# A change to a kernel

A Trainium2 kernel in raw Bass. Each change is traced through the code before it is run; then its result is given, and at the end why.

## The inputs

From the reference program:

~~~python
kernel_name = 'mk_recurrent_d2_jaxref_r8_d5fcc0'
~~~

The reference program's inputs, by name, type and shape:

~~~text
L0_attn_x: float32 [8, 256, 128]
L0_attn_W_in: float32 [256, 128]
L0_attn_W_conv: float32 [128, 1, 4]
L0_attn_b_conv: float32 [128]
L0_attn_W_xproj: float32 [32, 128]
L0_attn_W_dt: float32 [128, 128]
L0_attn_b_dt: float32 [128]
L0_attn_A_log: float32 [128, 16]
L0_attn_ln_gamma: float32 [128]
L0_attn_ln_beta: float32 [128]
L0_attn_W_out: float32 [128, 128]
L0_attn_b_out: float32 [128]
L0_ffn_Wr: float32 [128, 8]
L0_ffn_br: float32 [8]
L0_ffn_ln_g: float32 [128]
L0_ffn_ln_b: float32 [128]
L0_ffn_W1: float32 [8, 128, 512]
L0_ffn_b1: float32 [8, 512]
L0_ffn_W2: float32 [8, 512, 128]
L0_ffn_b2: float32 [8, 128]
L1_attn_in_proj_w: float32 [512, 128]
L1_attn_conv_w: float32 [256, 1, 4]
L1_attn_conv_b: float32 [256]
L1_attn_x_proj_w: float32 [192, 64]
L1_attn_dt_proj_w: float32 [256, 16]
L1_attn_dt_proj_b: float32 [256]
L1_attn_A_log: float32 [256, 16]
L1_attn_Dskip: float32 [256]
L1_attn_out_proj_w: float32 [128, 256]
L1_ffn_w_router: float32 [128, 8]
L1_ffn_w_gating: float32 [128, 8]
L1_ffn_w_gate: float32 [8, 128, 512]
L1_ffn_w_up: float32 [8, 128, 512]
L1_ffn_w_down: float32 [8, 512, 128]
~~~

## The kernel

This version passes the check below. Parts that the changes do not touch are left out, as marked.

~~~python
import concourse.bass as bass
from concourse import mybir
from contextlib import ExitStack
F32 = mybir.dt.float32
F32R = mybir.dt.float32r
ALU = mybir.AluOpType
ACT = mybir.ActivationFunctionType
AXX = mybir.AxisListType.X
B, L, D = 8, 256, 128
NB = 2
T = NB * L
PAIRS = B // NB
TT = T // 128
E, FT = 8, 4
UNITS = E * FT
N = 16
KC = 4
J1 = 2
C1 = J1 * N
Y_BANK, OUT_BANK, HID_BANK, DRIVE_BANK, UP_BANK, DX_BANK, HEAD_BANK = 0, 1, 2, 4, 5, 6, 7
RING = 4
SIX = 6
HIDS = 2
ROWS = 4
# ... lines 25 to 63 left out
CHUNKS1 = [c if c < 8 else c - 1 for c in range(C1)]
# ... lines 65 to 72 left out
PRODS = 2
LAST_GROUPS = [list(range(k, k + 4)) for k in range(0, 28, 4)] + [[28, 29], [30], [31]]
LAST_OF = {c: n for n, group in enumerate(LAST_GROUPS) for c in group}
LAST_SUM_AT = [max(CHUNKS1[group[-1]] + (4 if len(group) > 1 else 3), LATE + 1) for group in LAST_GROUPS]
LAST_Y = [LAST_OF[N * m + N - 1] + 1 for m in range(J1)]
FINISH_Y0 = CHUNKS1[N - 1] + SUM_LAG1 + 1
# ... lines 79 to 84 left out
DVE_LATE0 = {0: "y", 3: "yn1 yn2", 5: "shift", 7: "ynT", 9: "s gated"}
# ... lines 86 to 107 left out
for group in GROUPS0:
    free = range(RING_Y if len(group) == 1 else RING_Y - 1)
    PRODUCT_OF.append(min(free, key=lambda k: max([n for n, at in enumerate(PRODUCT_OF) if at == k], default=-1)))
def added(n):
    return sum(1 for group in GROUPS0[:n + 1] if len(group) > 1)
# ... lines 113 to 117 left out
    earlier = [n for n in range(min(g, PAIRS * N)) if CB_OF[n] == (CB_OF[g] if g < PAIRS * N else g - PAIRS * N)]
    return earlier[-1] if earlier else None
def cb_use(g):
    return CB_OF[:g + 1].count(CB_OF[g])
EARLY = dict(ident=128, vec0=V0_COLS, w_in0=2 * D, w_r0=E, w_dt0=D, w_row0=96, vec1=V1_COLS)
LATER = dict(w_out0=D, w_in1=2 * J1 * 128, w_r1=2 * E, w_row1=J1 * 96, w_out1=J1 * D)
SETUP_DVE = 16
def now(slots, u):
    if isinstance(slots, dict):
        return slots.get(u, "").split()
    return [c for c, at in enumerate(slots) if at == u]
def steps(slots):
    return " ".join(slots.values()).split()
# ... lines 131 to 133 left out
def pair_tail(own, last, s):
    i, u = divmod(s, UNITS)
    found = [(i, name) for name in now(last, u)] if i == PAIRS - 1 else []
    return ([(i - 1, name) for name in now(own, u + UNITS)] if i > 0 else []) + found
# ... lines 138 to 148 left out
    at, bank = STREAM.index(item), stream_bank(item)
    earlier = [k for k in items if stream_bank(k) == bank and STREAM.index(k) < at]
    return earlier[-1] if earlier else None
def added_last(c):
    return sum(1 for group in LAST_GROUPS for k in group[1:] if k < c)
def mixture_bank(i):
    return OUT_BANK if i == PAIRS - 1 else HEAD_BANK
# ... lines 156 to 160 left out
def freed(k, pair):
# ... lines 162 to 166 left out
    return max(n for n in range(UNITS) if PLACE[n] == PLACE[k]) + 1 - UNITS
class Signal:
    def __init__(self, sem, per0, per1, start):
        self.sem, self.per0, self.per1, self.start = sem, per0, per1, start
    def at0(self, i, n):
        return i * self.per0 + n + self.start
    def at1(self, i, n):
        return i * self.per1 + n + self.start + PAIRS * self.per0
class Chain:
    def __init__(self, eng, sem):
        self.eng, self.sem, self.n = eng, sem, 0
    def __call__(self, ins):
        self.n += 1
        ins.then_inc(self.sem, 1)
        self.eng.wait_ge(self.sem, self.n)
def build(nc, x, out, x1, crow, cwrow, sorted_in, sorted_out, w):
    ctx = ExitStack()
    with ctx:
        sb = lambda name, shape, dt=F32: ctx.enter_context(nc.sbuf_tensor(name, shape, dt))
# ... lines 186 to 188 left out
        def sig(name, per0=1, per1=1, start=1):
            signals.append(Signal(ctx.enter_context(nc.semaphore(name)), per0, per1, start))
            return signals[-1]
        bank = [ctx.enter_context(nc.psum_tensor(f"bank{k}", [128, 512], F32)) for k in range(8)]
# ... lines 193 to 199 left out
        ident, vec0, vec1, w_in0, w_r0, w_dt0, w_row0 = (part[n] for n in ("ident", "vec0", "vec1", "w_in0", "w_r0", "w_dt0", "w_row0"))
# ... lines 201 to 203 left out
        wh = sb("wh", [128, E, FT * 128], F32R)
        wl = sb("wl", [128, E, FT * 128], F32R)
        wd = sb("wd", [128, UNITS, D])
        wu = sb("wu", [128, E, FT * 128])
        xw = sb("xw", [128, 2, T])
        stage = xw
        negA0, negA1 = sb("negA0", [128, N]), sb("negA1", [128, J1 * N])
        half, ones = sb("half", [128, TT]), sb("ones", [128, 1])
        ones128, top_row = sb("ones128", [128, 128]), sb("top_row", [128, 128])
        warm = sb("warm", [128, 1])
        idle = sb("idle", [128, 1])
        xt, xn = sb("xt", [128, TT, D]), sb("xn", [128, TT, D])
        XNP = sb("XNP", [128, NB, KC - 1 + L])
        XNT = XNP[:, :, KC - 1:]
        def xn_tile(k):
            at = KC - 1 + 128 * (k % (L // 128))
            return XNP[:, k // (L // 128), at:at + 128]
# ... lines 221 to 251 left out
        CB = sb("CB", [128, ROWS, 2, T])
        decay, state = sb("decay", [128, SIX, T]), sb("state", [128, RING, T])
        drive = bank[DRIVE_BANK][:, :]
        product = sb("product", [128, PRODS + 1, T])
        addend = product[:, PRODS, :]
        xd, szm = sb("xd", [128, J1, T]), sb("szm", [128, J1, T])
        cwb = sb("cwb", [128, CWR, T])
        sg, hid = sb("sg", [128, SIX, T]), sb("hid", [128, 2, T])
# ... lines 260 to 276 left out
        xr, so = sb("xr", [128, TT, D]), sb("so", [128, TT, D])
        yn = so
        yfT = sb("yfT", [128, T])
        g = tg = tiles(yfT[:, :])
        no_first = product[:, 0, 0:NT * E]
# ... lines 282 to 289 left out
        zero_ready, zero_in = sig("zero_ready", start=0), sig("zero_in", start=0)
# ... lines 291 to 301 left out
        setup_act, setup_dve = sig("setup_act", start=0), sig("setup_dve", start=0)
        dve_step, pool_step, act_step = (ctx.enter_context(nc.semaphore(n)) for n in ("dve_step", "pool_step", "act_step"))
        x_in, r_in, x_out = sig("x_in", 0, 16, 0), sig("r_in", 16, 16, 0), sig("x_out", 16, 16, 0)
        rows_out = [sig("rows_out0", 32, 32), sig("rows_out1", 0, 32)]
        cb_in = [sig(f"cb_in{k}", 0, 32 * (C1 // ROWS), 0) for k in range(ROWS)]
# ... lines 307 to 313 left out
        head_read = sig("head_read", len(BANK0), len(BANK1))
# ... lines 315 to 319 left out
        xh_ready, xl_ready, xr_ready = sig("xh_ready", 0, 1), sig("xl_ready", 0, 1), sig("xr_ready", 0, 1)
        delta_ready, dx_ready = sig("delta_ready", 1, J1), sig("dx_ready", 1, J1)
        kept_ready = sig("kept_ready", 0, 1)
        drive_ready, decay_ready = sig("drive_ready", N, C1), sig("decay_ready", N, C1)
        state_ready, state_used = sig("state_ready", N, C1), sig("state_used", N, C1)
        product_ready = sig("product_ready", 0, 0)
        last_ready = sig("last_ready", 0, 0, 0)
        group_ready, summed = sig("group_ready", 0, J1), sig("summed", 0, 0)
        hid_ps, hid_ready, down_done = sig("hid_ps", 0, UNITS), sig("hid_ready", 0, UNITS, 2), sig("down_done", 0, UNITS, 2)
        xw_ready, silu_ready, up_ps = sig("xw_ready", 0, E), sig("silu_ready", 0, UNITS, 2), sig("up_ps", 0, UNITS, FT + 1)
        yfT_ready, yf_ps, tg_ready, g_ready = sig("yfT_ready", 0, 1), sig("yf_ps", 0, 1), sig("tg_ready"), sig("g_ready", 1, 1, 2)
        yT_ready, y_ps, yn_ready, ynT_ps, ynT_ready = sig("yT_ready", 1, J1), sig("y_ps", 1, 0), sig("yn_ready", 1, 0), sig("ynT_ps", 1, 0), sig("ynT_ready", 1, 0)
        tshift_ready = sig("tshift_ready", 1, 0, 0)
        tvar_ready, trstd_ready = sig("tvar_ready", 1, 0), sig("trstd_ready", 1, 0)
        yz_ready = sig("yz_ready", 0, J1)
        s_ps, s_read, gated, out_ready = sig("s_ps"), sig("s_read", 1, 0), sig("gated"), sig("out_ready")
# ... lines 336 to 338 left out
        def so_tile(i):
            return tiles(wu[:, i, :]) if i < 2 else so[:, :, :]
        def tail_bank(i):
            return bank[Y_BANK if i == PAIRS - 1 else UP_BANK]
        def cb_pair(g):
            k = CB_OF[g]
            return CB[:, k, :, :] if k < ROWS else cwb[:, :, :] if k == ROWS else szm[:, :, :]
# ... lines 346 to 357 left out
        def in1(i):
            return lambda signal, n: signal.at1(i, n)
        def extra_bank(j, name):
            return bank[BANK_OF10[name] if first_pair(j) else stream_bank(name)][:, :]
        def head_bank(j, name):
            return bank[BANK_OF10[name] if first_pair(j) else HEAD_BANK]
# ... lines 364 to 372 left out
        def _(sp):
# ... lines 374 to 380 left out
            def load_wd(e):
                sp.dma_start(wd[:, FT * e:FT * e + FT, :], w["Wd"][e].rearrange("(f p) d -> p f d", p=128)).then_inc(wd_in[e].sem, 16)
# ... lines 383 to 388 left out
            def load_cb0(g):
                if g % N == 0:
                    sp.wait_ge(rows_out[0].sem, rows_out[0].at0(g // N, 32))
                if cb_before(g) is not None:
                    sp.wait_ge(state_used.sem, state_used.at0(0, cb_before(g) + 1))
                src = crow[(g // N) % 2, 0, g % N:g % N + 1, :, :].rearrange("n k t -> n (k t)")
                sp.dma_start(cb_pair(g).rearrange("p k t -> p (k t)"), src.to_broadcast((128, 2 * T))).then_inc(cb0_in[CB_OF[g]].sem, 16)
            def load_cb1(j, c):
                if c % N == 0:
                    sp.wait_ge(rows_out[c // N].sem, rows_out[c // N].at1(j, 32))
                if j == 0 and c < ROWS:
                    sp.wait_ge(state_used.sem, state_used.at0(0, cb_before(PAIRS * N + c) + 1))
                else:
                    sp.wait_ge(state_used.sem, state_used.at1(j, c - ROWS + 1))
                m, n = c // N, c % N
                for h in range(2):
                    src = crow[j % 2, m, N * h + n:N * h + n + 1, :, :].rearrange("n k t -> n (k t)")
                    dst = CB[64 * h:64 * h + 64, c % ROWS, :, :].rearrange("p k t -> p (k t)")
                    sp.dma_start(dst, src.to_broadcast((64, 2 * T))).then_inc(cb_in[c % ROWS].sem, 16)
            def send_rows(j, layer, m):
                sp.wait_ge(*(use0(head_read, j, "row") if layer == 0 else use1(head_read, j, f"row{m}")))
# ... lines 410 to 424 left out
            def load_cw(j, e):
                if j == 0 and e == 0:
                    sp.wait_ge(state_used.sem, state_used.at0(0, max(g for g in range(PAIRS * N) if CB_OF[g] == ROWS) + 1))
# ... lines 428 to 433 left out
            def send_cw(j):
                sp.wait_ge(*use1(head_read, j, "cwT"))
                sp.dma_start(cwrow[j % 2, :, :], cwT[:, :]).then_inc(cw_out.sem, 16)
            def send_out(i, layer):
                at = out_ready.at0 if layer == 0 else out_ready.at1
                sp.wait_ge(out_ready.sem, at(i, 1))
                sp.dma_start(tokens(x1 if layer == 0 else out, i), so_tile(i) if layer == 0 else so[:, :, :]).then_inc(x_out.sem, 16)
            def load_residual(i, layer):
                at = out_ready.at0 if layer == 0 else out_ready.at1
                sp.wait_ge(out_ready.sem, at(i, 0))
                sp.dma_start(xr[:, :, :], tokens(x if layer == 0 else x1, i)).then_inc(r_in.sem, 16)
# ... lines 445 to 450 left out
            sp.wait_ge(zero_ready.sem, zero_ready.at0(0, 1))
# ... lines 452 to 537 left out
        def _(dve):
            v = nc.vector
            step = Chain(dve, dve_step)
            def split_low(e):
                dve.wait_ge(wh_ready.sem, wh_ready.at0(0, e + 1))
                v.tensor_tensor(wl[:, e, :], stage[:, e % 2, :], wh[:, e, :].bitcast(F32), ALU.subtract).then_inc(wl_ready.sem, 1)
# ... lines 544 to 601 left out
            def route_slots():
                dve.wait_ge(rank_ps.sem, rank_ps.at0(0, 1))
                dve.wait_ge(setup_dve.sem, setup_dve.at0(0, SETUP_DVE))
# ... lines 605 to 623 left out
                v.tensor_scalar(rows_of[:, :], owner_f[:, :], r_lane, None, ALU.add).then_inc(rows_of_ready.sem, 1)
            def tap(m, k, col, ready):
                cv = by_batch(conv[:, m, :])
                ins = v.scalar_tensor_tensor(out=cv, in0=xpad[:, m, :, k:k + L], scalar=col("conv", KC * m + k),
# ... lines 628 to 630 left out
                else:
                    ins.then_inc(ready.sem, 1)
# ... lines 633 to 636 left out
            def head0(name, j):
# ... lines 638 to 641 left out
                if name == "xs":
                    dve.wait_ge(th_ready.sem, th_ready.at0(j, 1))
                    dve.wait_ge(dx_ready.sem, dx_ready.at0(j, 0))
                    v.scalar_tensor_tensor(out=xs[:, 0, :], in0=th[:, :], scalar=1.0, in1=conv[:, 0, :],
                                           op0=ALU.add, op1=ALU.mult).then_inc(xs_ready.sem, 1)
                if name == "zx":
                    dve.wait_ge(*use0(head_ps, j, "z"))
                    dve.wait_ge(xs_ready.sem, xs_ready.at0(j, 1))
                    v.tensor_tensor(xs[:, 1, :], xs[:, 0, :], bank[HEAD_BANK][:, :], ALU.mult).then_inc(head_read.sem, 1)
# ... lines 651 to 654 left out
            def form_delta(at, k, m, tiles_, decayed):
# ... lines 656 to 658 left out
                v.tensor_tensor(delta[:, k, :], sp_x[:, m, :], sp_l[:, m, :], ALU.add).then_inc(delta_ready.sem, 1)
# ... lines 660 to 663 left out
            def drive0(g):
                dve.wait_ge(dx_ready.sem, dx_ready.at0(g // N, 1))
                cb_ready(dve, g)
                dve.wait_ge(state_ready.sem, state_ready.at0(0, g))
                v.tensor_tensor(drive, dx, cb_pair(g)[:, 1, :], ALU.mult).then_inc(drive_ready.sem, 1)
            def scan0(g):
                dve.wait_ge(decay_ready.sem, decay_ready.at0(0, g + 1))
                dve.wait_ge(drive_ready.sem, drive_ready.at0(0, g + 1))
                if g >= RING:
                    dve.wait_ge(state_used.sem, state_used.at0(0, g - RING + 1))
                v.tensor_tensor_scan(state[:, g % RING, :], place0(g), drive, 0.0, ALU.mult, ALU.add).then_inc(state_ready.sem, 1)
            def multiply0(g):
                dve.wait_ge(state_ready.sem, state_ready.at0(0, g + 1))
# ... lines 677 to 679 left out
                v.tensor_tensor(product[:, PRODUCT_OF[n], :], state[:, g % RING, :], cb_pair(g)[:, 0, :], ALU.mult).then_inc(state_used.sem, 1)
            def form_drive(at, c, m, tiles_):
                dve.wait_ge(dx_ready.sem, at(dx_ready, m + 1))
                dve.wait_ge(cb_in[c % ROWS].sem, at(cb_in[c % ROWS], (16 if tiles_ == 1 else 32) * (c // ROWS + 1)))
                dve.wait_ge(state_ready.sem, at(state_ready, c))
                v.tensor_tensor(drive, dx, CB[:, c % ROWS, 1, :], ALU.mult).then_inc(drive_ready.sem, 1)
            def scan(at, c):
                dve.wait_ge(decay_ready.sem, at(decay_ready, c + 1))
                dve.wait_ge(drive_ready.sem, at(drive_ready, c + 1))
                dve.wait_ge(state_used.sem, at(state_used, max(c - RING + 1, 0)))
                v.tensor_tensor_scan(state[:, c % RING, :], decay[:, PLACE[c], :], drive, 0.0,
                                     ALU.mult, ALU.add).then_inc(state_ready.sem, 1)
            def tail(i, name):
                if name == "y":
                    dve.wait_ge(summed.sem, summed.at0(0, SUMMED_BY[i]))
                    v.tensor_tensor(yT[:, 0, :], x_tile(i), bank[Y_BANK][:, :], ALU.add).then_inc(yT_ready.sem, 1)
# ... lines 696 to 700 left out
                if name == "ynT":
                    dve.wait_ge(ynT_ps.sem, ynT_ps.at0(i, 1))
                    v.tensor_scalar(ynT, tail_bank(i)[:, :], col0("gam"), col0("bet"), ALU.mult, ALU.add).then_inc(ynT_ready.sem, 1)
# ... lines 704 to 714 left out
            def gate0(i):
                dve.wait_ge(tg_ready.sem, tg_ready.at0(i, 1))
                v.scalar_tensor_tensor(out=tg[:, :, :], in0=tg[:, :, :], scalar=1.0, in1=got, op0=ALU.add, op1=ALU.mult).then_inc(g_ready.sem, 1)
            def gated0(i):
                dve.wait_ge(g_ready.sem, g_ready.at0(i, 1))
# ... lines 720 to 724 left out
                last.then_inc(gated.sem, 1)
# ... lines 726 to 749 left out
            def head1(name, j):
# ... lines 751 to 761 left out
                if name == "lmax":
                    dve.wait_ge(*use1(head_ps, j, "logits"))
                    lps = bank[HEAD_BANK][:, 0:2 * TT * E].rearrange("p (k e) -> p k e", e=E)
                    step(v.tensor_reduce(lmax[:, :], lps, AXX, ALU.max))
                    v.tensor_tensor(lg[:, :, :], lps, over_e(lmax[:, :]), ALU.subtract).then_inc(head_read.sem, 1)
                if name == "soft1":
                    dve.wait_ge(lexp_ready.sem, lexp_ready.at1(j, 1))
                    step(v.tensor_reduce(lsum[:, :], lexp[:, :, :], AXX, ALU.add))
                    step(v.reciprocal(linv[:, :], lsum[:, :]))
                    step(v.tensor_tensor(lexp[:, :, :], lexp[:, :, :], over_e(linv[:, :]), ALU.mult))
                if name == "soft2":
                    step(v.tensor_tensor(cw[:, :, :], lexp[:, 0:TT, :], lexp[:, TT:, :], ALU.mult))
                    step(v.tensor_reduce(lsum[:, 0:TT], cw[:, :, :], AXX, ALU.add))
                    step(v.tensor_scalar(lsum[:, 0:TT], lsum[:, 0:TT], 1e-9, None, ALU.add))
# ... lines 776 to 784 left out
            def low1(i):
                dve.wait_ge(xh_ready.sem, xh_ready.at1(i, 1))
                src = by_batch(bank[HEAD_BANK][:, :]) if first_pair(i) else XNT
                v.tensor_tensor(by_batch(XL[:, :]), src, by_batch(XH[:, :].bitcast(F32)), ALU.subtract).then_inc(xl_ready.sem, 1)
            def finish_hidden(i, u):
                dve.wait_ge(up_ps.sem, up_ps.at1(i, u + 1))
# ... lines 791 to 796 stand in the diff
                    dve.wait_ge(summed.sem, summed.at0(0, len(GROUPS0) + LAST_Y[m]))
                    v.tensor_tensor(yT[:, m, :], xd[:, m, :], bank[HEAD_BANK][:, :], ALU.add).then_inc(yT_ready.sem, 1)
                else:
                    dve.wait_ge(group_ready.sem, group_ready.at1(i, m + 1))
                    v.tensor_tensor(yT[:, m, :], xd[:, m, :], product[:, m, :], ALU.add).then_inc(yT_ready.sem, 1)
# ... lines 802 to 805 left out
            def slot1(i, u, head=None, j=None, late=None):
                at = in1(i)
                if late and late is not first_late:
                    late(u)
                for k, c in enumerate(now(CHUNKS1, u - 1)):
# ... lines 811 to 815 left out
                if u == 0:
                    form_dx(at, 0, 0, 0, 0)
                    for c in now(CHUNKS1, u):
                        form_drive(at, c, 0, J1)
                if u > 0:
                    for c in now(CHUNKS1, u)[:1]:
                        if c == N:
                            form_dx(at, 1, 1, 1, N)
# ... lines 824 to 829 stand in the diff
                    for name in now(DVE1, u):
                        head1(name, i + 1)
            def late1(i, u):
                if u < 2:
                    finish_hidden(i, UNITS - 2 + u)
                if u == 3:
                    finish_y(i, 1)
                if u == 5:
                    dve.wait_ge(tg_ready.sem, tg_ready.at1(i, 1))
                    v.scalar_tensor_tensor(out=g[:, :, :], in0=tg[:, :, :], scalar=1.0, in1=tiles(bank[mixture_bank(i)][:, :]),
                                           op0=ALU.add, op1=ALU.mult).then_inc(g_ready.sem, 1)
                if u == 5:
                    dve.wait_ge(g_ready.sem, g_ready.at1(i, 1))
# ... lines 843 to 848 stand in the diff
            v.memset(ones[:, :], 1.0).then_inc(setup_dve.sem, 1)
            v.memset(ones128[:, :], 1.0).then_inc(setup_dve.sem, 1)
            step(v.memset(top_row[:, :], 0.0))
            v.memset(top_row[0:1, :], 1.0).then_inc(setup_dve.sem, 1)
            step(v.memset(no_first, 1.0))
            v.memset(no_first.rearrange("p (e k) -> p e k", e=E)[:, :, 0:1], 0.0).then_inc(setup_dve.sem, 1)
            v.memset(xpad[:, :, :, 0:KC - 1].rearrange("p j b l -> p (j b) l"), 0.0).then_inc(setup_dve.sem, 1)
            v.memset(XNP[:, :, 0:KC - 1], 0.0).then_inc(setup_dve.sem, 1)
            for k in range(SIX):
                v.memset(by_batch(decay[:, k, :])[:, :, 0:1], 0.0).then_inc(setup_dve.sem, 1)
            first_stats(0)
            first_stats(1)
            first_norm(0)
            dve.wait_ge(setup_act.sem, setup_act.at0(0, 1))
            v.tensor_scalar(negA0[:, :], negA0[:, :], -1.0, None, ALU.mult).then_inc(setup_dve.sem, 1)
            v.tensor_scalar(negA1[:, :], negA1[:, :], -1.0, None, ALU.mult).then_inc(setup_dve.sem, 1)
            v.tensor_scalar(vec0[:, 0:KC + 1], vec0[:, 0:KC + 1], 0.5, None, ALU.mult).then_inc(setup_dve.sem, 1)
            dve.wait_ge(setup_dve.sem, setup_dve.at0(0, SETUP_DVE))
# ... lines 867 to 888 left out
            for s in range(PAIRS * UNITS):
# ... lines 890 to 892 left out
            for i in range(PAIRS - 1):
                for u in range(LATE if i else FIRST_LATE, UNITS):
# ... lines 895 to 897 left out
            for u in range(LATE, UNITS):
# ... lines 899 to 902 left out
        def _(pool):
# ... lines 904 to 930 left out
            def fetch(i):
# ... lines 932 to 934 left out
                else:
                    pool.wait_ge(g_ready.sem, g_ready.at0(i, 0))
# ... lines 937 to 951 left out
            def multiply1(i, c):
                if i == PAIRS - 1:
                    multiply_last(c)
                    return
                at = in1(i)
                m, k = divmod(c, N)
                pool.wait_ge(state_ready.sem, at(state_ready, c + 1))
                pool.wait_ge(cb_in[c % ROWS].sem, at(cb_in[c % ROWS], 32 * (c // ROWS + 1)))
                cs = CB[:, c % ROWS, 0, :]
                if k == 0:
                    if i == 0:
                        pool.wait_ge(summed.sem, summed.at0(0, len(GROUPS0)))
                    else:
                        pool.wait_ge(yT_ready.sem, yT_ready.at1(i - 1, m + 1))
                    p.tensor_tensor(product[:, m, :], state[:, c % RING, :], cs, ALU.mult).then_inc(state_used.sem, 1)
                else:
                    pool.wait_ge(group_ready.sem, at(group_ready, m))
                    p.tensor_tensor(addend, state[:, c % RING, :], cs, ALU.mult).then_inc(state_used.sem, 1)
                    pool.wait_ge(state_used.sem, at(state_used, c + 1))
                    ins = p.tensor_tensor(product[:, m, :], product[:, m, :], addend, ALU.add)
                    if k == N - 1:
                        ins.then_inc(group_ready.sem, 1)
                    else:
                        step(ins)
            def multiply_last(c):
                i = PAIRS - 1
                pool.wait_ge(state_ready.sem, state_ready.at1(i, c + 1))
                pool.wait_ge(cb_in[c % ROWS].sem, cb_in[c % ROWS].at1(i, 32 * (c // ROWS + 1)))
                cs = CB[:, c % ROWS, 0, :]
                n = LAST_OF[c]
                group, here = LAST_GROUPS[n], product[:, n % PRODS, :]
                if c == group[0]:
                    if n < PRODS:
                        pool.wait_ge(yT_ready.sem, yT_ready.at1(i - 1, n + 1))
                    else:
                        pool.wait_ge(summed.sem, summed.at0(0, len(GROUPS0) + n - PRODS + 1))
                    p.tensor_tensor(here, state[:, c % RING, :], cs, ALU.mult).then_inc(state_used.sem, 1)
                else:
                    if n > 0 or c > 1:
                        pool.wait_ge(last_ready.sem, last_ready.at0(0, added_last(c)))
                    else:
                        pool.wait_ge(group_ready.sem, group_ready.at1(i, 0))
                    p.tensor_tensor(addend, state[:, c % RING, :], cs, ALU.mult).then_inc(state_used.sem, 1)
                    pool.wait_ge(state_used.sem, state_used.at1(i, c + 1))
                    p.tensor_tensor(here, here, addend, ALU.add).then_inc(last_ready.sem, 1)
            def multiply0(g):
                pool.wait_ge(state_ready.sem, state_ready.at0(0, g + 1))
# ... lines 999 to 1002 left out
                if g == GROUPS0[n][0]:
                    if product_before(n, PRODUCT_OF[n]):
                        pool.wait_ge(summed.sem, summed.at0(0, product_before(n, PRODUCT_OF[n])))
                    if len(GROUPS0[n]) > 1 and product_before(n, PRODS):
                        pool.wait_ge(summed.sem, summed.at0(0, product_before(n, PRODS)))
                    if PRODUCT_OF[n] == PRODS and added(n):
                        pool.wait_ge(product_ready.sem, product_ready.at0(0, added(n)))
                    p.tensor_tensor(here, state[:, g % RING, :], cs, ALU.mult).then_inc(state_used.sem, 1)
                else:
                    if added(n - 1):
                        pool.wait_ge(product_ready.sem, product_ready.at0(0, added(n - 1)))
                    p.tensor_tensor(addend, state[:, g % RING, :], cs, ALU.mult).then_inc(state_used.sem, 1)
                    pool.wait_ge(state_used.sem, state_used.at0(0, g + 1))
                    ins = p.tensor_tensor(here, here, addend, ALU.add)
                    if g == GROUPS0[n][-1]:
                        ins.then_inc(product_ready.sem, 1)
# ... lines 1019 to 1028 left out
            def slot0(s):
                i, u = divmod(s, UNITS)
# ... lines 1031 to 1045 left out
            def add_residual(tile, at):
                pool.wait_ge(gated.sem, at(gated, 1))
                pool.wait_ge(r_in.sem, at(r_in, 16))
                p.tensor_tensor(tile, tile, xr[:, :, :], ALU.add).then_inc(out_ready.sem, 1)
# ... lines 1050 to 1055 left out
            def weigh_tokens(i, e):
                if e == 0 and first_pair(i):
                    pool.wait_ge(*use1(head_read, i, "xnT"))
# ... lines 1059 to 1066 left out
            def slot1(i, u, head=None, j=None, late=None):
                if u == 0 and late is first_late:
                    pool.wait_ge(wl_ready.sem, wl_ready.at0(0, E))
                    weigh_tokens(i, 0)
# ... lines 1071 to 1077 stand in the diff
                if u == LATE + 2:
                    pool.wait_ge(sp_l_ready.sem, at(sp_l_ready, 1))
                    pool.wait_ge(sp_x_ready.sem, at(sp_x_ready, J1))
                    pool.wait_ge(decay_ready.sem, at(decay_ready, 0))
                    pool.wait_ge(delta_ready.sem, at(delta_ready, 1))
                    p.tensor_tensor(delta[:, 1, :], sp_x[:, 1, :], sp_l[:, 1, :], ALU.add).then_inc(delta_ready.sem, 1)
# ... lines 1084 to 1089 left out
                if i + 1 < PAIRS:
                    if u == XW_SLOT:
                        weigh_tokens(i + 1, 0)
# ... lines 1093 to 1099 stand in the diff
            first_root(1)
            first_root(2)
            first_root(3)
# ... lines 1103 to 1108 left out
            for s in range(PAIRS * UNITS):
# ... lines 1110 to 1112 left out
            for i in range(PAIRS - 1):
                for u in range(LATE if i else FIRST_LATE, UNITS):
# ... lines 1115 to 1117 left out
            for u in range(LATE, UNITS):
# ... lines 1119 to 1122 left out
        def _(act):
            a = nc.scalar
            step = Chain(act, act_step)
            hb = bank[HEAD_BANK]
            def split_high(e):
                act.wait_ge(stage_in[e].sem, stage_in[e].at0(0, 16))
                a.activation(wh[:, e, :], stage[:, e % 2, :], ACT.Copy).then_inc(wh_ready.sem, 1)
# ... lines 1130 to 1147 left out
            def softplus(src, m, bdt, at_x, at_delta, at_l):
# ... lines 1149 to 1151 left out
                a.activation(sp_x[:, m, :], src[:, :], ACT.Relu, bias=bdt).then_inc(head_read.sem, 1)
# ... lines 1153 to 1155 left out
            def head0(name, j):
                if name == "xin":
                    act.wait_ge(*use0(head_ps, j, "xin"))
                    a.activation(xpad[:, 0, :, KC - 1:], by_batch(hb[:, :]), ACT.Copy).then_inc(head_read.sem, 1)
# ... lines 1160 to 1171 left out
                if name == "row":
                    act.wait_ge(*use0(head_ps, j, "row"))
                    act.wait_ge(rows_out[0].sem, rows_out[0].at0(j, 0))
                    a.activation(rows[:, 0, :], hb[0:96, :], ACT.Copy).then_inc(head_read.sem, 1)
            def head1(name, j):
# ... lines 1177 to 1184 left out
                if name == "xnT":
# ... lines 1186 to 1190 left out
                    a.activation(XNT, by_batch(hb[:, :]), ACT.Copy).then_inc(head_read.sem, 1)
                if name in ("xs0", "xs1"):
# ... lines 1193 to 1195 left out
                    a.activation(xs[:, m, :], extra_bank(j, f"xi{m}"), ACT.Silu, bias=col1("bconv", m)).then_inc(head_read.sem, 1)
# ... lines 1197 to 1200 left out
                if name == "lexp":
                    act.wait_ge(*use1(head_read, j, "logits"))
                    a.activation(lexp[:, 0:TT, :], lg[:, 0:TT, :], ACT.Exp)
                    a.activation(lexp[:, TT:, :], lg[:, TT:, :], ACT.Exp, scale=1.0 / GATE_TEMP).then_inc(lexp_ready.sem, 1)
                if name in ("sz0", "sz1"):
                    act.wait_ge(*use1(head_ps, j, f"z{m}"))
                    act.wait_ge(kept_ready.sem, kept_ready.at1(j, 0))
                    a.activation(sz[:, m, :], extra_bank(j, f"z{m}"), ACT.Silu).then_inc(head_read.sem, 1)
                if name == "cwT":
                    act.wait_ge(*use1(head_ps, j, "cwT"))
                    act.wait_ge(cw_out.sem, cw_out.at1(j, 0))
                    a.activation(cwT[:, :], head_bank(j, "cwT")[0:E, :], ACT.Copy).then_inc(head_read.sem, 1)
                if name in ("row0", "row1"):
                    act.wait_ge(*use1(head_ps, j, name))
                    act.wait_ge(rows_out[m].sem, rows_out[m].at1(j, 0))
                    a.activation(rows[:, m, :], head_bank(j, name)[0:96, :], ACT.Copy).then_inc(head_read.sem, 1)
# ... lines 1217 to 1229 left out
            def hand_over1(i):
                act.wait_ge(*use1(head_read, i, "xnT"))
                act.wait_ge(hid_ps.sem, hid_ps.at1(i, 0))
                a.activation(by_batch(XH[:, :]), XNT, ACT.Copy).then_inc(xh_ready.sem, 1)
            def keep(i):
                act.wait_ge(*use1(head_read, i, "xi1"))
# ... lines 1236 to 1238 left out
                act.wait_ge(*use1(head_read, i, "z1"))
                act.wait_ge(yz_ready.sem, yz_ready.at1(i, 0))
                a.activation(szm[:, :, :], sz[:, :, :], ACT.Copy, scale=0.5).then_inc(kept_ready.sem, 1)
            def exponential(at, c, m, negA, free):
                act.wait_ge(delta_ready.sem, at(delta_ready, m + 1))
                act.wait_ge(state_ready.sem, at(state_ready, free))
                a.activation(by_batch(decay[:, PLACE[c], :])[:, :, 1:], by_batch(delta[:, m, :])[:, :, 1:], ACT.Exp,
                             scale=negA[:, c:c + 1]).then_inc(decay_ready.sem, 1)
            def decay0(g):
                act.wait_ge(delta_ready.sem, delta_ready.at0(g // N, 1))
                if g >= SIX:
                    act.wait_ge(state_ready.sem, state_ready.at0(0, g - SIX + 1))
# ... lines 1251 to 1266 left out
            def take_out(b):
# ... lines 1268 to 1270 left out
                a.activation(blk_out[:, b % 2, :, :], bank[OUT_BANK][:, 0:BLOCK].rearrange("p (k d) -> p k d", k=2), ACT.Copy).then_inc(blk_out_ready.sem, 1)
            def tanh0(i):
                act.wait_ge(got_in.sem, got_in.at0(i, 16 * TT))
                act.wait_ge(hp_ready.sem, hp_ready.at0(0, 1))
                act.wait_ge(gated.sem, gated.at0(i, 0))
# ... lines 1276 to 1312 left out
            def late0(i, u):
                for name in now(ACT_LATE0, u):
                    tail(i, name)
                if u == 2:
                    head1("xr", 0)
# ... lines 1318 to 1321 left out
            def slot1(i, u, head=None, j=None, late=None):
                e = u // FT
                if u == 0 and late is first_late:
                    act.wait_ge(g_ready.sem, g_ready.at0(PAIRS, 0))
# ... lines 1326 to 1336 left out
                elif late:
                    late(u)
                if u == (LATE if i else FIRST_LATE):
                    keep(i)
                if i + 1 < PAIRS:
# ... lines 1342 to 1352 stand in the diff
            a.activation(negA0[:, :], vec0[:, V0["alog"]:V0["alog"] + N], ACT.Exp)
            a.activation(negA1[:, :], vec1[:, V1["alog"]:V1["alog"] + J1 * N], ACT.Exp).then_inc(setup_act.sem, 1)
            first_norm(0)
            copy_x(0)
            first_norm(1)
            act.wait_ge(setup_dve.sem, setup_dve.at0(0, SETUP_DVE))
# ... lines 1359 to 1372 left out
            for s in range(PAIRS * UNITS):
# ... lines 1374 to 1376 left out
            for i in range(PAIRS - 1):
                for u in range(LATE if i else FIRST_LATE, UNITS):
# ... lines 1379 to 1381 left out
            for u in range(LATE, UNITS):
# ... lines 1383 to 1386 left out
        def _(pe):
            t = nc.tensor
            hb = bank[HEAD_BANK]
            def transposes(dst, src, done):
                for k in range(TT):
                    last = t.transpose(dst[:, 128 * k:128 * k + 128], src(k), ident[:, :])
# ... lines 1393 to 1411 left out
            def head0(name, j):
                pe.wait_ge(head_read.sem, head_read.at0(j, BANK0.index(name)))
# ... lines 1414 to 1452 left out
            def head_free(j, name):
# ... lines 1454 to 1459 left out
                pe.wait_ge(head_read.sem, head_read.at1(j, order.index(same[-1]) + 1 if same else 0))
# ... lines 1461 to 1468 left out
            def project(j, name, taps):
                m = int(name[2])
                dst = extra_bank(j, name[:3])
                for k in taps:
                    w_k = w_cv[:, k, :] if k < KC - 1 else w_in1[:, 0:J1 * 128]
                    ins = t.matmul(by_batch(dst), w_k[:, 128 * m:128 * m + 128], XNP[:, :, k:k + L], start=(k == 0), stop=(k == KC - 1))
                if KC - 1 in taps:
                    ins.then_inc(head_ps.sem, 1)
            def head1(name, j):
# ... lines 1478 to 1484 left out
                if name == "xnT":
                    if not first_pair(j):
                        pe.wait_ge(g_ready.sem, g_ready.at1(j, -1))
                    pe.wait_ge(xn_ready.sem, xn_ready.at1(j, 1))
                    transposes(hb, lambda k: xn[:, k, :], head_ps)
                if name in ("xi0", "xi0a"):
                    pe.wait_ge(*use1(head_read, j, "xnT"))
# ... lines 1492 to 1510 left out
                if name == "cwT":
                    pe.wait_ge(choice_ready.sem, choice_ready.at1(j, 1))
                    for k in range(TT):
                        last = t.transpose(head_bank(j, name)[0:E, 128 * k:128 * k + 128], cw[:, k, :], ident[:, :])
                    last.then_inc(head_ps.sem, 1)
                m = int(name[-1]) if name[-1] in "01" else 0
                if name in ("row0", "row1"):
                    pe.wait_ge(*use1(head_read, j, f"xi{m}"))
                    head_product(head_bank(j, name)[0:96, :], w_row1[:, 96 * m:96 * m + 96], xs[:, m, :])
                if name in ("dt0", "dt1"):
                    pe.wait_ge(*use1(head_read, j, f"row{m}"))
                    head_product(head_bank(j, name)[:, :], w_dt1[32:64, 128 * m:128 * m + 128], rows[32:64, m, :])
            def three_passes(dst, e, f, stop):
                ws = slice(128 * f, 128 * f + 128)
                t.matmul(dst, wh[:, e, ws], XH[:, :], start=True, stop=False)
                t.matmul(dst, wh[:, e, ws], XL[:, :], start=False, stop=False)
                return t.matmul(dst, wl[:, e, ws], XH[:, :], start=False, stop=stop)
            def sum_product(n):
                group = GROUPS0[n]
                i, c = divmod(group[0], N)
                if c == 0:
                    pe.wait_ge(yT_ready.sem, yT_ready.at0(i, 0))
                if len(group) == 1:
                    pe.wait_ge(state_used.sem, state_used.at0(0, group[0] + 1))
                else:
                    pe.wait_ge(product_ready.sem, product_ready.at0(0, added(n)))
                t.matmul(bank[Y_BANK][:, :], ident[:, :], product[:, PRODUCT_OF[n], :], start=(c == 0), stop=(group[-1] % N == N - 1)).then_inc(summed.sem, 1)
            def sum_last(n):
                group = LAST_GROUPS[n]
                if n == 0:
                    pe.wait_ge(g_ready.sem, g_ready.at1(PAIRS - 1, 0))
                    pe.wait_ge(head_read.sem, head_read.at1(PAIRS, 0))
                if n == LAST_Y[0]:
                    pe.wait_ge(yT_ready.sem, yT_ready.at1(PAIRS - 1, 1))
                if len(group) == 1:
# ... lines 1546 to 1552 stand in the diff
                if u == 0:
                    pe.wait_ge(xl_ready.sem, xl_ready.at1(i, 1))
                    if first_pair(i):
                        pe.wait_ge(*use1(head_read, 0, "cwT"))
# ... lines 1557 to 1559 left out
                if before is None:
                    pe.wait_ge(silu_ready.sem, silu_ready.at1(i, u + 1 - HIDS))
                elif isinstance(before, int):
                    pe.wait_ge(silu_ready.sem, silu_ready.at1(i, before + 1))
                else:
                    pe.wait_ge(*use1(head_read, i + 1, before))
# ... lines 1566 to 1584 left out
            def slot0(s):
                i, u = divmod(s, UNITS)
# ... lines 1587 to 1600 left out
            def transpose_mixture(i, at, last_read):
                pe.wait_ge(yfT_ready.sem, at(yfT_ready, 1))
                pe.wait_ge(head_read.sem, last_read)
                transposes(bank[mixture_bank(i)], lambda k: yfT[:, 128 * k:128 * k + 128], yf_ps)
# ... lines 1605 to 1607 left out
            def up1(i, u):
# ... lines 1609 to 1614 left out
                if up_before(i, u) is None:
# ... lines 1616 to 1618 left out
                if u == (LATE if i else FIRST_LATE):
                    pe.wait_ge(s_read.sem, s_read.at1(i, 0))
                    pe.wait_ge(gated.sem, gated.at1(i, 0))
                t.matmul(bank[up_bank(i, u)][:, :], wu[:, e, 128 * f:128 * f + 128], xw[:, e % 2, :], start=True, stop=True).then_inc(up_ps.sem, 1)
            def down1(i, u):
                if u == 0:
                    if i == 0:
                        pe.wait_ge(head_read.sem, head_read.at1(1, 0))
                    pe.wait_ge(yfT_ready.sem, yfT_ready.at1(i, 0))
# ... lines 1628 to 1634 stand in the diff
                    late(u)
                more = i + 1 < PAIRS
                if u % FT == 0:
                    for k in range(1 if more and u // FT in EXTRA else 2, FT):
                        gate1(i, u + k)
                if u % FT == FT - 1 and u + 1 < UNITS:
# ... lines 1641 to 1652 left out
                if u == UNITS - 1 and more:
# ... lines 1654 to 1661 left out
            def late1(i, u):
                if u == 0:
                    up1(i, UNITS - 1)
                if u < LAG1:
                    down1(i, UNITS - LAG1 + u)
# ... lines 1667 to 1674 stand in the diff
                    for k in range(TT):
                        for m in range(J1):
                            last = t.matmul(bank[Y_BANK][:, 128 * k:128 * k + 128], yT[:, m, 128 * k:128 * k + 128], w_out1[:, m, :],
# ... lines 1678 to 1680 left out
            pe.wait_ge(setup_dve.sem, setup_dve.at0(0, SETUP_DVE - 3))
# ... lines 1682 to 1695 left out
            for s in range(PAIRS * UNITS):
# ... lines 1697 to 1699 left out
            for i in range(PAIRS - 1):
                for u in range(LATE if i else FIRST_LATE, UNITS):
# ... lines 1702 to 1704 left out
            for u in range(LATE, UNITS):
# ... lines 1706 to 1780 left out
~~~

## The check

Each version is built for the chip and then run in the instruction-level simulator with its race detector on. The run must end, and the outputs must be finite and agree with the reference within bounds. A version can fail by a data race, a semaphore race, a deadlock, NaN or inf, wrong values, a read of memory that it has not written, or a refusal by the build. The simulator fills memory that was never written with NaN and refuses most reads of bytes that still belong to an earlier tile.

## Change 1, to the kernel above

~~~diff
--- before.py
+++ after.py
@@ -791,6 +791,11 @@
                 dve.wait_ge(silu_ready.sem, silu_ready.at1(i, u + 1))
                 dve.wait_ge(down_done.sem, down_done.at1(i, u - 1))
                 v.tensor_tensor(hid[:, u % 2, :], sg[:, PLACE[u], :], bank[up_bank(i, u)][:, :], ALU.mult).then_inc(hid_ready.sem, 1)
+            def multiply_end():
+                i, c = PAIRS - 1, C1 - 1
+                dve.wait_ge(state_ready.sem, state_ready.at1(i, c + 1))
+                dve.wait_ge(last_ready.sem, last_ready.at0(0, added_last(c)))
+                v.tensor_tensor(addend, state[:, c % RING, :], CB[:, c % ROWS, 0, :], ALU.mult).then_inc(state_used.sem, 1)
             def finish_y(i, m):
                 dve.wait_ge(kept_ready.sem, kept_ready.at1(i, 1))
                 if i == PAIRS - 1:
@@ -824,6 +829,8 @@
                         form_drive(at, c, c // N, J1)
                 if late is first_late:
                     late(u)
+                if i == PAIRS - 1 and CHUNKS1[C1 - 1] == u - 1:
+                    multiply_end()
                 if u == FINISH_Y0:
                     finish_y(i, 0)
                 if i + 1 < PAIRS:
@@ -843,6 +850,10 @@
                     dve.wait_ge(s_ps.sem, s_ps.at1(i, 1))
                     dve.wait_ge(x_out.sem, x_out.at1(i, 0))
                     v.tensor_tensor(so[:, :, :], g[:, :, :], tiles(bank[Y_BANK][:, :]), ALU.mult).then_inc(gated.sem, 1)
+                    if i == PAIRS - 1:
+                        dve.wait_ge(gated.sem, gated.at1(i, 1))
+                        dve.wait_ge(r_in.sem, r_in.at1(i, 16))
+                        v.tensor_tensor(so[:, :, :], so[:, :, :], xr[:, :, :], ALU.add).then_inc(out_ready.sem, 1)
             first_late = lambda u: late0(PAIRS - 1, u)
             v.memset(half[:, :], -0.5).then_inc(setup_dve.sem, 1)
             v.memset(yfT[:, :], 0.0).then_inc(zero_ready.sem, 1)
@@ -1071,7 +1082,8 @@
                 if u == 0:
                     weigh_tokens(i, 1)
                 for c in now(CHUNKS1, u - 1):
-                    multiply1(i, c)
+                    if i < PAIRS - 1 or c < C1 - 1:
+                        multiply1(i, c)
                 if u > 0 and late:
                     late(u)
                 at = in1(i)
@@ -1093,7 +1105,7 @@
                     for name in now(POOL1, u):
                         head1(name, i + 1)
             def late1(i, u):
-                if u == 5:
+                if u == 5 and i < PAIRS - 1:
                     add_residual(so[:, :, :], in1(i))
             first_late = lambda u: late0(PAIRS - 1, u)
             first_root(0)
@@ -1342,11 +1354,16 @@
                     for name in now(ACT1, u):
                         head1(name, i + 1)
             def late1(i, u):
-                if u == 2:
+                if u == 2 and i < PAIRS - 1:
                     act.wait_ge(down_done.sem, down_done.at1(i, UNITS))
                     a.activation(yfT[:, :], bank[OUT_BANK][:, :], ACT.Copy).then_inc(yfT_ready.sem, 1)
                 if u == 4:
-                    act.wait_ge(yf_ps.sem, yf_ps.at1(i, 1))
+                    if i < PAIRS - 1:
+                        act.wait_ge(yf_ps.sem, yf_ps.at1(i, 1))
+                    else:
+                        act.wait_ge(down_done.sem, down_done.at1(i, UNITS))
+                        act.wait_ge(yfT_ready.sem, yfT_ready.at1(i, 0))
+                        act.wait_ge(g_ready.sem, g_ready.at1(i, 0))
                     a.activation(tg[:, :, :], tiles(bank[mixture_bank(i)][:, :]), ACT.Tanh, scale=0.5).then_inc(tg_ready.sem, 1)
             first_late = lambda u: late0(PAIRS - 1, u)
             act.wait_ge(early_in.sem, early_in.at0(0, 16))
@@ -1546,7 +1563,7 @@
                     pe.wait_ge(state_used.sem, state_used.at1(PAIRS - 1, group[0] + 1))
                 else:
                     pe.wait_ge(last_ready.sem, last_ready.at0(0, added_last(group[-1] + 1)))
-                t.matmul(bank[HEAD_BANK][:, :], ident[:, :], product[:, n % PRODS, :], start=(n in (0, LAST_Y[0])),
+                t.matmul(bank[HEAD_BANK][:, :], ident[:, :], product[:, PRODS if n == len(LAST_GROUPS) - 1 else n % PRODS, :], start=(n in (0, LAST_Y[0])),
                          stop=(n + 1 in LAST_Y)).then_inc(summed.sem, 1)
             def gate1(i, u):
                 e, f = u // FT, u % FT
@@ -1628,7 +1645,12 @@
                 if u % FT == 0:
                     pe.wait_ge(wd_in[u // FT].sem, wd_in[u // FT].at0(0, 16))
                 pe.wait_ge(hid_ready.sem, hid_ready.at1(i, u + 1))
-                ins = t.matmul(bank[OUT_BANK][:, :], wd[:, u, :], hid[:, u % 2, :], start=(u == 0), stop=(u == UNITS - 1))
+                if i == PAIRS - 1:
+                    for k in range(TT):
+                        ins = t.matmul(bank[OUT_BANK][:, 128 * k:128 * k + 128], hid[:, u % 2, 128 * k:128 * k + 128], wd[:, u, :],
+                                       start=(u == 0 and k == 0), stop=(u == UNITS - 1))
+                else:
+                    ins = t.matmul(bank[OUT_BANK][:, :], wd[:, u, :], hid[:, u % 2, :], start=(u == 0), stop=(u == UNITS - 1))
                 ins.then_inc(down_done.sem, 1)
             def slot1(i, u, head=None, j=None, late=None):
                 if u == 0 and late:
@@ -1667,8 +1689,8 @@
                 if i == PAIRS - 1:
                     for n in now(LAST_SUM_AT, UNITS + u):
                         sum_last(n)
-                if u == 3:
-                    transpose_mixture(i, in1(i), head_read.at1(PAIRS, 0) if i is PAIRS - 1 else head_read.at1(i + 2, 0))
+                if u == 3 and i < PAIRS - 1:
+                    transpose_mixture(i, in1(i), head_read.at1(i + 2, 0))
                 if u == 4:
                     pe.wait_ge(yz_ready.sem, yz_ready.at1(i, J1))
                     pe.wait_ge(hid_ready.sem, hid_ready.at1(i, UNITS + (SPARED - 1 if i + 1 < PAIRS else 0)))
~~~

### Trace

1. The diff, hunk by hunk.
 - DVE gains `multiply_end`, which writes `addend` (`product[:, 2, :]`) from `state` slot 3 and `CB` row 3, and increments `state_used`.
 - DVE `slot1` calls it for pair 3 when `CHUNKS1[31] == u - 1`.
 - DVE `late1` u=5 adds `xr` to `so` for pair 3 and increments `out_ready`.
 - Pool `slot1` skips c=31 in pair 3.
 - Pool `late1` drops `add_residual` for pair 3.
 - ACT `late1` skips the `yfT` copy in pair 3 and tanh waits on `down_done`, `yfT_ready` and `g_ready`.
 - PE `sum_last` reads `product` slot 2 for the last group.
 - PE `down1` in pair 3 swaps the operands and writes four 128-column parts of OUT_BANK.
 - PE `late1` drops `transpose_mixture` for pair 3.

2. Constants. PAIRS=4, UNITS=32, N=16, C1=32, TT=4, ROWS=4, RING=4, PRODS=2. `CHUNKS1[0]`=0, `CHUNKS1[8]`=7, `CHUNKS1[29]`=28, `CHUNKS1[30]`=29, `CHUNKS1[31]`=30. `LAST_GROUPS` has ten groups: n=0..6 of four chunks, n=7 = [28, 29], n=8 = [30], n=9 = [31]. Thus `multiply_end` stands in DVE slot 31, and Pool multiplies c=30 in slot 30.

3. `down1`, pair 3. With `hid[:, u % 2, 128k:128k+128]` stationary and `wd[:, u, :]` moving, the output is [128 tokens, 128 D], exactly what the copy and four transposes used to give. First trip: u=0, k=0 has start=True. The Trainium skill's PSUM page states that `first_mm` clears the bits of the whole 2 KiB bank over the written quadrants, so k=1..3 at u=0 overwrite, and u=1..31 accumulate. A start on every k would also clear bits, but only before u=1; the single start is sound. `down_done` rises on k=3 only. The TensorE page says matmuls complete in program order, so the other three parts have landed and `hid` is read out by then. Both operands are F32 in SBUF and the output spans 512 columns in total, one bank. This place closes.

4. ACT tanh, pair 3. It reads OUT_BANK after `down_done.at1(3, 32)`, the same value the removed copy waited for. It writes `tg`, which is `yfT`. Does DVE still read `g` of pair 2 for `gated`? PE's `up1` at u=LATE waits `gated.at1(i, 0)`, so the later up products, hidden values and `down_done` of pair 3 lie behind it. The pair 2 transposes of `yfT` precede pair 2's own tanh. DVE then reads OUT_BANK after `tg_ready`, so the two engines do not meet in the bank. The removed transposes were the only printed consumers of pair 3's `yfT_ready` and the only source of its `yf_ps`; both printed waits on these for pair 3 are removed or lowered to n=0. This closes.

5. Residual add. DVE waits `gated.at1(3, 1)` after its own multiply, which covers the same-engine read-after-write, then `r_in.at1(3, 16)` as Pool did. `out_ready` of pair 3 gets one increment, now from DVE. Earlier `out_ready` increments come before, since `gated` waits `x_out.at1(i, 0)`, behind the earlier sends. `send_out` still waits the same count. Closed.

6. `multiply_end`, data. c=31: `state` slot 3 comes from the scan in the same DVE slot, awaited by `state_ready.at1(3, 32)`. CB row 3 was awaited by DVE itself in `form_drive` at slot 30: 32 * (31 // 4 + 1) = 256 above base. `added_last(31)` = 7*3 + 1 = 22, so the wait on `last_ready` holds until Pool's addition for c=29, the last reader of `addend`, is complete. The PE reads slot 2 for n=9. The buffer is safe.

7. `multiply_end`, semaphore. `state_used` was incremented in layer 1 by Pool alone, in order of c. In pair 3 it is now Pool for c=0..30 and DVE for c=31. With B the base `at1(3, 0)`, after c=29 the value is B+30. Two increments remain: Pool's c=30 and DVE's c=31. Is the first ordered before the second?
 - `last_ready` >= 22 is met by the addition of c=29, which comes before Pool's multiply of c=30.
 - `scan` for c=31 waits `state_used.at1(3, 28)`, met by c=27.
 - `form_drive` for c=31 waits `dx_ready`, `cb_in[3]` and `state_ready`. That load's own wait is `state_used.at1(3, 28)`.
 - `state_ready.at1(3, 32)` is DVE's own.
 None of them covers c=30.

8. Could PE order them indirectly? `finish_hidden` in DVE waits `up_ps`, `silu_ready` and `down_done`. PE sums n=8 no earlier than slot `CHUNKS1[30] + 3` = 32, after DVE's slot 31 work, and n=7 no earlier than 28 + 4 = 32. So PE's slot 31 products carry nothing that awaits Pool's c=30. The DVE slot lines 811 to 815 are left out; no printed wait supplies the order.

9. Who waits on the ambiguous value? `sum_last(8)` has a one-chunk group and executes `pe.wait_ge(state_used.sem, state_used.at1(PAIRS - 1, group[0] + 1))`, that is B+31. It means "Pool has written c=30 into `product[:, 0, :]`". With DVE's c=31 done first, the value is B+30+1 = B+31 and the wait passes while Pool may still be writing slot 0. Pool's c=30 also waits for `summed` through group 6, so it can be late while DVE does not wait for that. `sum_last(9)` waits B+32, which needs both, and is sound.

10. Would the schedule hide it? Pool starts c=30 right after the addition that frees DVE, unless its `summed` wait holds it, and DVE's two-input multiply is about twice as fast per element on the GPSIMD page. Either may finish first. Even when Pool wins, the wait for B+31 can be met by either of two unordered increments. The first reported fault is on the semaphore; the read of `product[:, 0, :]` would be the data side of the same fault.

11. Weighing. The down product in token layout, the tanh without transposes and the DVE residual all close. The remaining fault is the shared count of `state_used`: c=30 on Pool and c=31 on DVE are unordered, and `sum_last(8)` tells them apart by value only. The forecast is a semaphore race, with a stale product slot as the less likely label.

Verdict before the run: it fails with a semaphore race (chance of passing: 14 in 100).

### Result

The version failed with a semaphore race.

~~~text
SemaphoreRace: PE (I-8945) waits for semaphore $215 state_used >= 192, which can be met by Pool (I-5115) (incremented it to 192) and also by DVE (I-3578) (incremented it to 193): on hardware the wait may pass after either.
~~~

## Trying a fix

Steps 7 and 9 found it: PE's wait for `state_used` >= 192 is `sum_last(8)`; Pool's increment to 192 is c=30, DVE's to 193 is `multiply_end`. DVE's completion needs another count: `last_ready`, whose 22 `multiply_end` already awaits, keeps both multiplies concurrent.

~~~diff
--- before.py
+++ after.py
@@ -796,5 +796,5 @@
                 dve.wait_ge(state_ready.sem, state_ready.at1(i, c + 1))
                 dve.wait_ge(last_ready.sem, last_ready.at0(0, added_last(c)))
-                v.tensor_tensor(addend, state[:, c % RING, :], CB[:, c % ROWS, 0, :], ALU.mult).then_inc(state_used.sem, 1)
+                v.tensor_tensor(addend, state[:, c % RING, :], CB[:, c % ROWS, 0, :], ALU.mult).then_inc(last_ready.sem, 1)
             def finish_y(i, m):
                 dve.wait_ge(kept_ready.sem, kept_ready.at1(i, 1))
@@ -1560,8 +1560,8 @@
                 if n == LAST_Y[0]:
                     pe.wait_ge(yT_ready.sem, yT_ready.at1(PAIRS - 1, 1))
-                if len(group) == 1:
+                if len(group) == 1 and n + 1 < len(LAST_GROUPS):
                     pe.wait_ge(state_used.sem, state_used.at1(PAIRS - 1, group[0] + 1))
                 else:
-                    pe.wait_ge(last_ready.sem, last_ready.at0(0, added_last(group[-1] + 1)))
+                    pe.wait_ge(last_ready.sem, last_ready.at0(0, added_last(group[-1] + 1) + (1 if len(group) == 1 else 0)))
                 t.matmul(bank[HEAD_BANK][:, :], ident[:, :], product[:, PRODS if n == len(LAST_GROUPS) - 1 else n % PRODS, :], start=(n in (0, LAST_Y[0])),
                          stop=(n + 1 in LAST_Y)).then_inc(summed.sem, 1)
~~~

In pair 3 only Pool now raises `state_used`, so 192 means c=30 alone. DVE raises `last_ready` to 23 after awaiting 22, hence after every increment counted by the wait of `sum_last(7)`; `sum_last(9)` waits for 23. No printed wait needs the dropped 193rd count. The remaining risk is a left-out line that uses that total, or another fault behind the first, perhaps in the new down product; neither seems likely. Chance of passing: 82 in 100.

The patched version stopped with an error in the simulator.

~~~text
RuntimeError: I-8955: start=False matmul into bank1 outside an open accumulation group in that PSUM bank (none started, already stopped, or the data belongs to another group): missing start=True?
~~~

### A second try, on top of the first

The first fault is gone: no semaphore race is reported, and another fault that it hid now shows. The message refuses a start=False matmul into bank1, which is `OUT_BANK`. In pair 3 `down1` opens one group for the bank, at u=0 and k=0, but sets `stop=(u == UNITS - 1)` on all four parts. At u=31 the k=0 product therefore closes the group, and k=1, with start=False, follows outside it. Step 3 weighed the single start and not the four stops. The line at fault is the new `start=(u == 0 and k == 0), stop=(u == UNITS - 1)`. The repair tried here closes the group once, on its last product, k = TT - 1. A start on every k would instead clear the bank's bits between parts.

~~~diff
--- before.py
+++ after.py
@@ -1649,5 +1649,5 @@
                     for k in range(TT):
                         ins = t.matmul(bank[OUT_BANK][:, 128 * k:128 * k + 128], hid[:, u % 2, 128 * k:128 * k + 128], wd[:, u, :],
-                                       start=(u == 0 and k == 0), stop=(u == UNITS - 1))
+                                       start=(u == 0 and k == 0), stop=(u == UNITS - 1 and k == TT - 1))
                 else:
                     ins = t.matmul(bank[OUT_BANK][:, :], wd[:, u, :], hid[:, u % 2, :], start=(u == 0), stop=(u == UNITS - 1))
~~~

The group in bank 1 now opens with the first of its 128 products and stops with the last, so no product of pair 3 falls outside it. `down_done` still rises on k=3, after the stop, and tanh reads only then. The arithmetic and counts do not change. The risk is a further fault in the lines that run after this point, such as tanh, the gate or the residual; the trace found these sound. Chance of passing: 84 in 100.

The patched version passed the check.

The run confirms both repairs together in the simulator; the patched version was not run on a chip. It cures the race and meets the simulator's rule on groups: `sum_last(8)` and `sum_last(9)` wait on different semaphores, and the down products form one group. No order is added between Pool's c=30 and DVE's c=31, so their overlap and the rest of the change stay. The refusal names neither u nor k; the pass after only the `stop` changed bears out that reading.

## Why change 1 failed

A wait must not be satisfiable by either of two increments that nothing orders; the first message states this rule. Before the change Pool alone counted these chunks, in order. On a chip the result could be wrong: if DVE is first, PE may read slot 0 while it still holds group 6 or is half written. That bad order was not run.

The second rule is the simulator's: here a product without a start must fall inside an accumulation group that is still open in its bank, so of the down products in bank 1 that share one start only the last may carry the stop. The old single product per u did both by itself. The Trainium skill's PSUM page gives `last_mm` no observable effect on hardware, so the early stop itself would clear no bits there; the second edit satisfies the simulator's rule and changes nothing that a chip would compute.

The trace in hindsight. The first forecast, a semaphore race, was right, and steps 7 and 9 decided it: two unordered increments after B+30, and a wait for B+31. With B = 161 these are 191 and 192. Recounting 22, 28, 256 and the slots 31 and 32 gives the same values.

Step 3 was wrong to close the down product, and step 11 repeats it. The single start is sound, and the patched version keeps it and passes, but the step never looked at `stop`, which the diff set on all four parts of u=31. The race hid that fault. The step's aside on a start at every k must not be read as harmless either: by the same PSUM page the start at k=3 would clear the bits of the first three parts, and u=1 would then overwrite their u=0 products.

To carry over. When one item of a counted series moves to another engine, check every wait on the shared semaphore whose threshold lies below the final total, and ask of each increment that the wait does not count whether it is ordered after the wait or after all the increments that the wait does count; if it is ordered after neither and the wait can also be met by it in place of a counted one, it races. When one product is split into several in a bank, check the stop as well as the start.
